# A change to a kernel

A Trainium2 kernel in raw Bass. Each change is traced through the code before it is run; then its result is given, and at the end why.

## The inputs

From the reference program:

~~~python
kernel_name = 'mk_adaln_d2_jaxref_r8_0a9a56'
~~~

The reference program's inputs, by name, type and shape:

~~~text
L0_attn_x: float32 [4, 512, 128]
L0_attn_Wqkv: float32 [384, 128]
L0_attn_Wout: float32 [128, 128]
L0_attn_bout: float32 [128]
L0_ffn_rms_w: float32 [128]
L0_ffn_gate_w: float32 [8, 128]
L0_ffn_W1: float32 [8, 128, 512]
L0_ffn_b1: float32 [8, 512]
L0_ffn_W2: float32 [8, 512, 128]
L0_ffn_b2: float32 [8, 128]
L0_c: float32 [4, 128]
L0_wmod: float32 [128, 768]
L1_attn_past_states: float32 [2, 1, 256, 128]
L1_attn_Wq: float32 [128, 128]
L1_attn_bq: float32 [128]
L1_attn_Wk: float32 [128, 128]
L1_attn_bk: float32 [128]
L1_attn_Wv: float32 [128, 128]
L1_attn_bv: float32 [128]
L1_attn_Wo: float32 [128, 128]
L1_attn_bo: float32 [128]
L1_attn_Wrq: float32 [128, 128]
L1_attn_brq: float32 [128]
L1_attn_Wrk: float32 [128, 128]
L1_attn_brk: float32 [128]
L1_attn_Wrv: float32 [128, 128]
L1_attn_brv: float32 [128]
L1_attn_Wg: float32 [256, 128]
L1_attn_bg: float32 [128]
L1_ffn_Wg: float32 [128, 8]
L1_ffn_W1: float32 [8, 128, 512]
L1_ffn_W3: float32 [8, 128, 512]
L1_ffn_W2: float32 [8, 512, 128]
L1_c: float32 [4, 128]
L1_wmod: float32 [128, 768]
~~~

## The kernel

This version passes the check below. Parts that the changes do not touch are left out, as marked.

~~~python
from contextlib import ExitStack
import concourse.bass as bass
from concourse import mybir
F32 = mybir.dt.float32
F32R = mybir.dt.float32r
BF16 = mybir.dt.bfloat16
I32 = mybir.dt.int32
U32 = mybir.dt.uint32
ALU = mybir.AluOpType
ACT = mybir.ActivationFunctionType
# ... lines 11 to 17 stand in the diff
BR = {"qkv": (0, 384), "o0": (384, 128), "o1": (512, 128), "rq": (640, 128), "rkv": (768, 256), "g": (1024, 128)}
# ... lines 19 to 26 stand in the diff
GROUP_OF = tuple(tuple(g for q in range(3) for g in range(len(GROUPS[l])) if q in GROUPS[l][g]) for l in range(2))
ROWS = tuple(tuple(sum(TILES_OF[q] for q in qs) for qs in GROUPS[l]) for l in range(2))
FULL = tuple((128 * 2 * sum(TILES_OF[:q + 1]) - 127 * E + 127) // 128 for q in range(2))
MOST = (128 * 2 * sum(TILES_OF) + 127 * E) // 128
OLD = (128 * 2 * sum(TILES_OF[:2]) + 127 * E) // 128 - FULL[1]
SLOTS = (tuple(n + E - 1 for n in ROWS[0]), (FULL[0], FULL[1] - FULL[0], MOST - FULL[1]))
OFF = (0, FULL[0], FULL[1])
PER, SPARE = 16, 24
# ... lines 35 to 40 left out
ROW = 132
ST_TAKES = ("mT",)
CLAMPED = "VectorE has bounded the numbers by the last expert or tile before it writes them"
LAG = 2
# ... lines 45 to 51 stand in the diff
ZERO_PARTS = [(0, g, j) for g in range(2) for j in range(0, SLOTS[0][g], 8)] + [(1, 0, E * PER + j) for j in range(0, SPARE, 8)]
L0_UNITS = [("L0", b, b, g) for b in range(NB) for g in range(4)]
L1_SEQ = [("self", 0), ("self", 1), ("rec", 0), ("self", 2), ("rec", 1), ("self", 3), ("rec", 2), ("rec", 3)]
L1_UNITS = [(kind, k, b, g) for k, (kind, b) in enumerate(L1_SEQ) for g in range(4)]
# ... lines 56 to 67 stand in the diff
def in_turn(*gens):
    for g in gens:
        yield from g
def slow(g):
    for _ in g:
# ... lines 73 to 91 left out
def xs_loads(l, c):
    return sum(chunk_tiles(1, k) if l else 1 for k in range(c % 4, c + 1, 4))
# ... lines 94 to 102 stand in the diff
    return next((m for m in range(n - 1, -1, -1) if weight_set(l, m) == weight_set(l, n)), None)
def v_at(g):
    return VG * g - 16 * (g % 2)
def plan():
    order, flags = [], set()
    def do(*phase):
        order.append(phase)
# ... lines 110 to 118 left out
    def prep_qkv(l, b, k):
        do("xh", l, b)
        yield from wait(2)
        do("hT", l, b)
        yield
# ... lines 124 to 130 stand in the diff
            for b in range(NB):
                do("scb", l, b)
# ... lines 133 to 147 left out
        for what in ("Va1", "Kbd2"):
# ... lines 149 to 158 left out
    def qprep(l, u, unit):
        do("ldq", l, u)
        yield
    def front(l, u, unit):
# ... lines 163 to 175 left out
        yield from wait(AFTER_MAX[l])
        do("mT", l, u)
        flags.add(("shifted", l, u))
# ... lines 179 to 185 stand in the diff
            if l == 0:
                for j in range(4):
# ... lines 188 to 212 left out
    def epi0(b):
        do("oT0", b)
        yield
        do("proj0", b)
        if b < 3:
            yield
# ... lines 219 to 234 stand in the diff
        do("gate", b)
        yield
        do("half", b)
# ... lines 238 to 245 left out
    def token_rows(l, b):
        gap = 1 if b == 3 else 2
        yield from ln_stats(f"rows{l}{b}", [b], gap)
        for part in ("rows", "rowsC", "rowsS"):
            do(part, l, b)
            if b < 3 or part == "rowsS":
                yield
        if l == 0:
            do("rms", b)
            yield
            do("rmsum", b)
            yield from wait(gap + 3 if b < 3 else gap)
            do("rmsrec", b)
        yield from wait(3)
        do("rowsT", l, b)
        yield from wait(2 if b < 3 else 1)
        do("logits", l, b)
        yield
    def route(l, q):
# ... lines 265 to 309 left out
        for ph in chain:
# ... lines 311 to 360 left out
        ns, tiles, chunks, where = SLOTS[l][0], TILES[l], CHUNKS[l], CHUNK_OF[l]
# ... lines 362 to 405 left out
    def leftovers():
        for q in (1, 2):
            for n in range(TILES_OF[q]):
                do("gather", 0, q, n)
                yield from wait(2)
        for b in (2, 3):
            yield from wait(6)
            yield from slow(combine(0, b))
        for t in range(4):
            yield
            do("clearRV", t)
            do("clearkst", t)
        do("past1")
    def prep_next():
        while ("sum", 0, 0) not in flags:
            yield
        yield from ln_stats("next", [0], 3)
        do("xh", 1, 0)
# ... lines 424 to 433 stand in the diff
    def past_prep():
        do("past0")
        yield
        do("pastT")
        yield
        for t in range(4):
            do("pastkv", t)
            yield
        do("past2")
    def past_keys():
        for g in range(4):
            do("pastK", g)
            yield from wait((6, 14, 4, 4)[g])
    def modulation(b):
        do("modsgn", 1, b)
        yield
# ... lines 450 to 455 stand in the diff
        hops = (wait(n) for n in HOPS)
        do("oTr", b, k)
        yield from next(hops)
# ... lines 459 to 505 left out
    def wiping():
        for k in range(E):
            do("wipe", k)
            yield from wait(16)
    def pipeline(l, units, prep, fast):
        starts = {}
# ... lines 512 to 518 stand in the diff
            starts.setdefault(step, []).append(slow(g))
        for step, g in fast:
            starts.setdefault(step, []).append(g)
        play(starts)
# ... lines 523 to 532 left out
    do("clear", "Kbd0")
    do("clear", "Kbd1")
# ... lines 535 to 548 stand in the diff
             + [(at["ln", b], ln_stats(f"b{b}", [b], 2)) for b in range(1, NB)] + [(6, constants())],
             [(0, clearing()), (at["route", 0], in_turn(token_rows(0, 0), token_rows(0, 1), route(0, 0))),
              (at["route", 1], in_turn(epi0(2), token_rows(0, 2), route(0, 1))), (at["first"], first_tokens(0)),
              (at["experts"], experts(0)),
# ... lines 553 to 569 stand in the diff
                                 (at["route", 1], in_turn(token_rows(1, 2), route(1, 1))),
# ... lines 571 to 579 stand in the diff
    return ph[0] in ST_TAKES
class Waits:
    def __init__(self, eng):
        self.eng, self.had = eng, {}
    def wait_ge(self, s, v):
        if v > self.had.get(s.name, 0):
            self.eng.wait_ge(s, v)
            self.had[s.name] = v
def program(nc, d):
    with ExitStack() as ctx:
        base = (nc.sbuf_base + 63) // 64 * 64
        top = [base]
        def sem(name):
            return ctx.enter_context(nc.semaphore(name))
        def at(name, shape, dt, off):
            return nc.alloc_sbuf_tensor_at(name, shape, dt, offset=off)
# ... lines 596 to 608 left out
        ident = sb("ident", [128, 128])
# ... lines 610 to 617 stand in the diff
        back8, marks16 = iotas[:, 0:E], iotas[:, 8:24]
        rowno = iotas[:, 64:88]
        mask_off = top[0]
# ... lines 621 to 625 left out
        wo = [sb("wo0", [128, 128])]
        wqkv1_off = top[0]
        wqkv.append(sb("wqkv1", [128, 384]))
        wo.append(sb("wo1", [128, 128]))
# ... lines 630 to 634 left out
        wrq = sb("wrq", [128, 128])
        wrkv = sb("wrkv", [128, 256])
        wg = sb("wg", [128, 2, 128])
# ... lines 638 to 652 left out
        RKT = at("RKT", [128, 4, 512], F32R, fw0)
        QK0 = top[0]
# ... lines 655 to 666 stand in the diff
        Et = [sb(f"Et{i}", [128, 2, 512]) for i in range(4)]
        rv0 = top[0]
# ... lines 669 to 673 left out
        hT = sb("hT", [128, 512])
# ... lines 675 to 682 left out
        oT = sb("oT", [128, 512])
        outs0 = top[0]
        outs = [sb(f"outs{i}", [128, 512]) for i in range(2)]
        kst = at("kst", [128, 4, 512], F32, outs0)
        outT0 = top[0]
        outT = [sb(f"outT{i}", [128, 512]) for i in range(2)]
# ... lines 689 to 704 left out
        ffns = []
# ... lines 706 to 804 left out
        Xd1 = nc.dram_tensor("Xd1", ((E * PER + SPARE) * 128, ROW), F32, kind="Internal").ap()
        Yd = [nc.dram_tensor(f"Yd0{g}", (SLOTS[0][g] * 128, D), F32, kind="Internal").ap() for g in range(2)]
        Dq = [nc.dram_tensor(f"Dq{i}", (H, 32, 512), F32, kind="Internal").ap() for i in range(2)]
        Dk = [nc.dram_tensor(f"Dk{i}", (H, 32, 512), F32, kind="Internal").ap() for i in range(2)]
# ... lines 809 to 813 left out
        units = [L0_UNITS, L1_UNITS]
        def number(*names):
            return {ph: n for n, ph in enumerate(ph for ph in order if ph[0] in names)}
        def before(ph, *names):
            return sum(p[0] in names for p in order[:spot_of[ph]])
# ... lines 819 to 835 left out
        n_split = number("split")
        n_ksplit = {ph: n for n, ph in enumerate(p for p in order if p[0] == "split" and (p[1] == 0 or L1_SEQ[p[3]][0] == "self"))}
# ... lines 838 to 840 left out
        L1_KEYS = [u for u, unit in enumerate(L1_UNITS) if unit[0] != "rec"]
        def earlier(ph, names, same):
            return next((p for p in order[:spot_of[ph]][::-1] if p[0] in names and same(p)), None)
# ... lines 844 to 856 stand in the diff
            return k_staged, 48 * (n_ksplit["split", l, (k, L1_SEQ[k][1])[l], k] + 1)
        def has_keys(l, k):
            return l == 0 or L1_SEQ[k][0] == "self"
# ... lines 860 to 871 stand in the diff
        def filled(ph):
            return n_misc[ph] + 1
        def taken(ph):
            return (dve_took, n_dve[ph] + 1) if by_vector(ph) else (act_took, n_act[ph] + 1)
# ... lines 876 to 887 stand in the diff
        q_high, k_high, q_low, k_low = sem("q_high"), sem("k_high"), sem("q_low"), sem("k_low")
        xs_in = [[sem(f"xs_in{l}{i}") for i in range(4)] for l in range(2)]
        y_stored = [[sem(f"y_stored{l}{i}") for i in range(4)] for l in range(2)]
        scattered = [[sem(f"scattered{l}{g}") for g in range(len(SLOTS[l]))] for l in range(2)]
        gathered = [[sem(f"gathered{l}{b}") for b in range(NB)] for l in range(2)]
        out_stored = sem("out_stored")
        misc_full, act_took, dve_took = sem("misc_full"), sem("act_took"), sem("dve_took")
        mx_full, mx_red = sem("mx_full"), sem("mx_red")
        st_full, exp_done = sem("st_full"), sem("exp_done")
        pv_half, pvs_done = sem("pv_half"), sem("pvs_done")
        hid1_full, hid3_full, y_full = sem("hid1_full"), sem("hid3_full"), sem("y_full")
        silu_done, h_done, y_out = sem("silu_done"), sem("h_done"), sem("y_out")
# ... lines 900 to 903 left out
        norm_done, res_done, comb_done = sem("norm_done"), sem("res_done"), sem("comb_done")
# ... lines 905 to 908 left out
        dve_step, pool_step = sem("dve_step"), sem("pool_step")
        rows_set, squares_done = sem("rows_set"), sem("squares_done")
        z_mc, z_v, z_kbd, z_ones, z_zero = sem("z_mc"), sem("z_v"), sem("z_kbd"), sem("z_ones"), sem("z_zero")
# ... lines 912 to 948 left out
        L0_TILES = len(TILES[0])
# ... lines 950 to 954 left out
        def _(e):
            sp = Waits(e)
            def load(key, out, src):
                e.dma_start(out, src).then_inc(ld[key], 16)
            for ph in order:
                what, a = ph[0], ph[1:]
                if what == "begin":
                    load("x0", x[:, 0:4, :], d["x"][0].rearrange("(t p) n -> p t n", p=128))
                    load("id", ident[:, :], d["ident"])
                    load("brow", brf[:, :], d["brow"])
                    load("cols2", cols2[:, :], d["cols2"])
                    for i in range(2):
# ... lines 967 to 995 stand in the diff
                    n = q_no(l, u)
                    sp.wait_ge(ld[f"rows{k % 2}"], 32)
                    sp.wait_ge(*q_stored(l, k))
                    if n >= NQ:
                        l_, u_ = (0, n - NQ) if n - NQ < 16 else (1, n - NQ - 16)
                        sp.wait_ge(st_full, n_st["st", l_, u_, 3, 3] + 1)
                    if l and 0 < u < NQ:
                        sp.wait_ge(y_full, before(("between",), "output"))
                        sp.wait_ge(comb_done, before(("between",), "combine"))
# ... lines 1005 to 1008 left out
                elif what == "ldk":
                    l, u = a
                    kind, k, b, g = units[l][u]
                    slot = n_ksplit["split", l, b, k] % 2
                    sp.wait_ge(ld[f"rows{slot}"], 32)
                    sp.wait_ge(*k_stored(l, k))
                    if l == 0:
                        if u >= 3:
                            sp.wait_ge(st_full, n_st["st", 0, u - 3, 3, 3] + 1)
                        else:
                            sp.wait_ge(z_kbd, u + 1)
                        for j in range(4):
                            e.dma_start(Kbd[u % 3][32 * j:32 * j + 32, j, :].bitcast(F32), Dk[slot][4 * g + j, :, :]
# ... lines 1022 to 1037 stand in the diff
                    e.dma_start(xh[:, :].rearrange("p (s n) -> p s n", s=4),
                                d["past"].rearrange("q o (c p) n -> p (q o c) n", p=128)).then_inc(ld["past"], 16)
                elif what == "loadx":
# ... lines 1041 to 1043 left out
                    for part in range(g + 1) if l else (g,):
                        sp.wait_ge(scattered[l][part], 16 * ROWS[l][part] * (l + 1))
                    if c % 4 >= 2 or c % 4 and l == 0:
                        sp.wait_ge(pv_half, FFN_PV[l])
# ... lines 1048 to 1056 left out
                    _, ids = nc.values_load_multi_w_load_instructions(
                        ffns[1].ids[0:1, OFF[g] + j:OFF[g] + j + m], engines=[mybir.EngineType.SP], min_val=0,
                        max_val=E * PER + SPARE - 1)
                    for t in range(m):
                        rows = Xd1.rearrange("(s p) n -> p s n", p=128)[:, bass.ds(ids[t], 1), :]
# ... lines 1062 to 1082 left out
            def settle(ins):
                nonlocal steps
                ins.then_inc(pool_step, 1)
                steps += 1
                pool.wait_ge(pool_step, steps)
# ... lines 1088 to 1257 left out
        def _(e):
# ... lines 1259 to 1264 left out
            def load(key, out, src):
                e.dma_start(out, src).then_inc(ld[key], 16)
            def evict(ph, out, func=ACT.Copy, **kw):
                act.wait_ge(misc_full, filled(ph))
                e.activation(out, bank(ph)[:, :], func, **kw).then_inc(act_took, 1)
            for ph in order:
                what, a = ph[0], ph[1:]
# ... lines 1272 to 1277 stand in the diff
                    act.wait_ge(ld["wqkv0"], 16)
                    load("mask", maskw[:, :], d["mask"])
                    load("wm0r", wmod[0][:, 256:768], d["wmod0"][:, 256:768])
# ... lines 1281 to 1296 left out
                elif what == "zeros":
# ... lines 1298 to 1300 left out
                    wide = (D, ROW)[l]
                    e.dma_start((Xd1 if l else Xd0[g]).rearrange("(s p) n -> p s n", p=128)[:, j:j + m, :],
                                zero[:, 0:wide].unsqueeze(1).broadcast_to([128, m, wide])).then_inc(zeroed[l], 16)
                elif what == "wipe":
                    k, = a
                    blank, rows = 128 * E * PER, 128 * PER
# ... lines 1307 to 1321 left out
                elif what == "w1":
                    act.wait_ge(pv_half, 2 * before(ph, "pv"))
                    act.wait_ge(misc_full, before(ph, *MISC))
                    act.wait_ge(comb_done, before(ph, "combine"))
# ... lines 1326 to 1336 stand in the diff
                    if n:
                        act.wait_ge(q_staged, 48 * n)
                    if l == 0:
                        evict(ph, Xq[:, :])
                    else:
                        act.wait_ge(ld["bcol"], 16)
# ... lines 1343 to 1367 left out
                elif what == "mT":
                    l, u = a
                    rows = 64 if units[l][u][0] == "rec" else 32
# ... lines 1371 to 1376 left out
                elif what == "st":
                    l, u, c, j = a
                    s = n_st[ph]
                    q0 = 128 * c if l == 0 else 0
# ... lines 1381 to 1383 left out
                    e.activation(Et[s // 2 % 4][:, j % 2, q0:512], bank(ph)[:, q0:512], ACT.Exp,
                                 scale=SCALE).then_inc(exp_done, 1)
# ... lines 1386 to 1399 left out
                elif what == "outs":
                    b, = a
                    if b >= 2:
                        act.wait_ge(blend_done, n_blend["blend", b - 2, L1_SEQ.index(("rec", b - 2))] + 1)
                    else:
                        act.wait_ge(misc_full, filled(("pastK", 3)))
                    evict(ph, outs[b % 2][:, :])
                elif what == "outT":
# ... lines 1408 to 1414 stand in the diff
                    l, b = a
                    gone = oT_let_go(ph)
                    if gone is not None:
                        act.wait_ge(gone[0], gone[1])
                    if l == 0:
                        act.wait_ge(ld["rms"], 16)
# ... lines 1421 to 1508 left out
        def _(e):
# ... lines 1510 to 1518 left out
            def turn(src, n=4):
                for t in range(n):
                    ins = nc.tensor.transpose(bank(ph)[:, t * 128:(t + 1) * 128], src(t), ident[:, :])
                ins.then_inc(misc_full, 1)
# ... lines 1523 to 1538 left out
            for ph in order:
# ... lines 1540 to 1546 left out
                if what == "modcol":
                    l, = a
                    pe.wait_ge(sc_done, 1)
                    pe.wait_ge(ld[f"wm{l}"], 16)
                    for i in range(2):
                        ins = nc.tensor.matmul(bank(ph)[:, 4 * i:4 * i + 4], wmod[l][:, i * 128:(i + 1) * 128],
                                               sc[:, 4 * l:4 * l + 4], start=True, stop=True)
# ... lines 1554 to 1559 stand in the diff
                    l, b = a
                    pe.wait_ge(scb_done, n_scb["scb", l, b] + 1)
                    pe.wait_ge(ld[("wm0r", "wm1")[l]], 16)
                    nc.tensor.matmul(bank(ph)[:, :], scb[:, 4 * l + b, :], wmod[l][:, 256:768],
                                     start=True, stop=True).then_inc(misc_full, 1)
                elif what == "hT":
                    l, b = a
# ... lines 1567 to 1572 stand in the diff
                    pe.wait_ge(ld[f"wqkv{l}"], 16)
                    n0 = 0 if what == "pq" else 128
                    nc.tensor.matmul(bank(ph)[:, :], wqkv[l][:, n0:n0 + 128], hT[:, :], start=True, stop=True).then_inc(misc_full, 1)
# ... lines 1576 to 1587 left out
                elif what == "mT":
                    l, u = a
                    pe.wait_ge(mcol_done, n_mcol["mcol", l, u] + 1)
                    nc.tensor.transpose(bank(ph)[:, 0:128], Mc[l][u % 2][:, :], ident[:, :]).then_inc(misc_full, 1)
                elif what == "mx":
                    l, u, t, j = a
                    kind, k, b, g = units[l][u]
                    n = 128 * (t + 1) if l == 0 else 512
                    r = slice(32 * j, 32 * j + 32) if l else slice(0, 128)
                    pe.wait_ge(*q_ready(l, u))
                    if kind == "rec":
# ... lines 1599 to 1605 stand in the diff
                elif what == "st":
                    l, u, c, j = a
# ... lines 1608 to 1614 stand in the diff
                elif what in ("pva", "pv"):
                    l, u, c = a
                    kind, k, b, g = units[l][u]
                    rec = kind == "rec"
                    cols = slice(128 * c, 512) if l == 0 else slice(0, 256) if what == "pva" else slice(256, 512)
                    first, done = c == 0 and (rec or g % 2 == 0), c == 3 and (rec or g % 2 == 1)
                    if first:
                        pe.wait_ge(pvs_done, before(ph, "fin"))
# ... lines 1623 to 1651 left out
                elif what == "proj0":
                    pe.wait_ge(*taken(("oT0", a[0])))
                    pe.wait_ge(ld["wo0"], 16)
                    project([oT], [wo[0][:, :]], "o0")
                elif what == "outs":
                    b, = a
                    pe.wait_ge(*taken(("oT1", b, L1_SEQ.index(("self", b)))))
                    pe.wait_ge(ld["wo1"], 16)
# ... lines 1660 to 1667 stand in the diff
                    pe.wait_ge(ld["wrq"], 16)
                    nc.tensor.matmul(bank(ph)[:, :], wrq[:, :], outT[b % 2][:, :], start=True, stop=True).then_inc(misc_full, 1)
                elif what == "gate":
                    b, = a
                    pe.wait_ge(*taken(("oTr", b, L1_SEQ.index(("rec", b)))))
                    pe.wait_ge(ld["wg"], 16)
# ... lines 1674 to 1769 left out
        def _(e):
# ... lines 1771 to 1773 left out
            def step(ins):
                nonlocal steps
                ins.then_inc(dve_step, 1)
                steps += 1
            def settle():
                dve.wait_ge(dve_step, steps)
# ... lines 1780 to 1787 left out
            def high(dst, src):
                return e.tensor_scalar(dst.bitcast(I32), src.bitcast(I32), HI, None, ALU.bitwise_and)
# ... lines 1790 to 1796 left out
            for ph in order:
# ... lines 1798 to 1872 left out
                elif what == "hT" and by_vector(ph):
                    l, b = a
                    hT_free(ph)
                    dve.wait_ge(modcol_done, l + 1)
# ... lines 1877 to 1882 stand in the diff
                    dve.wait_ge(*taken(("pq", l, b, k) if has_keys(l, k) else ("rq", b, k)))
                    if n:
                        dve.wait_ge(q_staged, 48 * n)
                        high(hq[:, :], Xq[:, :]).then_inc(q_high, 1)
                    else:
                        high(hq[:, :], Xq[:, :]).then_inc(q_high, 1)
                        dve.wait_ge(q_high, 1)
                        e.tensor_tensor(Xq[:, :], Xq[:, :], hq[:, :], ALU.subtract).then_inc(q_low, 1)
# ... lines 1891 to 1900 left out
                elif what == "mx":
                    l, u, t, j = a
                    kind, k, b, g = units[l][u]
# ... lines 1904 to 2074 left out
                        e.tensor_tensor(r["both"][:, :, :], r["hot0"][:, :, :], r["hot1"][:, :, :], ALU.add).then_inc(hot_done, 1)
# ... lines 2076 to 2087 left out
                    e.tensor_copy(r["rank"][:, :, :], bank(ph)[:, 0:8 * nt].rearrange("p (n e) -> p n e", e=E)).then_inc(dve_took, 1)
# ... lines 2089 to 2100 left out
                    step(e.tensor_tensor(r["rank"][:, :, :], r["rank"][:, :, :], r["carry"][:, :, 0:nt].rearrange("p e n -> p n e"), ALU.add))
# ... lines 2102 to 2399 left out
def kernel(**inputs):
# ... lines 2401 to 2409 left out
    arrays = {
# ... lines 2411 to 2417 left out
        "iotas": np.tile(np.concatenate([8 - np.arange(8), 128 * np.arange(16), np.arange(40), 128 * np.arange(24) + 1]).astype(np.float32), (128, 1))
        + (np.arange(88)[None, :] >= 64).astype(np.float32) * q[:, None].astype(np.float32),
# ... lines 2420 to 2426 stand in the diff
        "b2": np.tile(a["L0_ffn_b2"].reshape(1, -1), (128, 1)),
        "wqkv0": a["L0_attn_Wqkv"].T,
# ... lines 2429 to 2439 left out
        "gatew1": a["L1_ffn_Wg"],
        "L1W1": a["L1_ffn_W1"],
# ... lines 2442 to 2447 stand in the diff
        host["in_" + name] = np.ascontiguousarray(v)
        aps[name] = nc.dram_tensor("in_" + name, v.shape, mybir.dt.from_np(v.dtype), kind="ExternalInput").ap()
# ... lines 2450 to 2453 left out
~~~

## The check

Each version is built for the chip and then run in the instruction-level simulator with its race detector on. The run must end, and the outputs must be finite and agree with the reference within bounds. A version can fail by a data race, a semaphore race, a deadlock, NaN or inf, wrong values, a read of memory that it has not written, or a refusal by the build. The simulator fills memory that was never written with NaN and refuses most reads of bytes that still belong to an earlier tile.

## Change 1, to the kernel above

~~~diff
--- before.py
+++ after.py
@@ -11,7 +11,7 @@
 AX = mybir.AxisListType
 NB, NT, D, H, DH = 4, 16, 128, 16, 8
 F, E = 512, 8
-NQ = 4
+NQ, NK = 4, 4
 SCALE = DH ** -0.5
 HI = -4096
 VG, VW = 144, 576
@@ -19,8 +19,8 @@
 NBR = 1152
 NW, LEAD = 5, 3
 NRING, NST = 4, 3
-KPREP, QPREP, FRONT, BACK = (3, 4), 0, (10, 12), (34, 36)
-AFTER_MAX, FINISH = (2, 3), (2, 5)
+KPREP, QPREP, FRONT, BACK = (3, 1), (0, 2), (10, 12), (35, 40)
+AFTER_MAX, FINISH = (2, 2), (2, 3)
 PARTS = ((0, 1), (2,), (3,))
 TILES_OF = tuple(4 * len(bs) for bs in PARTS)
 GROUPS = (((0,), (1, 2)), ((0,), (1,), (2,)))
@@ -45,7 +45,7 @@
 HOPS = (1, 1, 0, 2, 0, 0, 1, 3, 0, 0, 1, 1, 1, 0)
 SENDS = (1, 1, 1)
 LAST_USE = (15, 27)
-WARM = (8, 6, 3, 24)
+WARM = (8, 6, 3, 12, 14)
 EARLY = tuple(range(1, NW))
 AHEAD = ()
 NA, NF = len(AHEAD), 4
@@ -56,12 +56,12 @@
 TILES = [[(g, j) for g in range(len(SLOTS[l])) for j in range(SLOTS[l][g])] for l in range(2)]
 CHUNKS = [[(g, j) for g in range(len(SLOTS[l])) for j in range(0, SLOTS[l][g], 4)] for l in range(2)]
 CHUNK_OF = [{(g, j): (CHUNKS[l].index((g, j // 4 * 4)), j % 4) for g, j in TILES[l]} for l in range(2)]
-STEPS0 = {("qkv", 1): 40, ("qkv", 2): 104, ("qkv", 3): 168, ("epi", 0): 106, ("epi", 1): 170, ("ln", 1): 16, ("ln", 2): 72,
+STEPS0 = {("qkv", 1): 34, ("qkv", 2): 98, ("qkv", 3): 162, ("epi", 0): 106, ("epi", 1): 170, ("ln", 1): 16, ("ln", 2): 72,
           ("ln", 3): 136, ("route", 0): 186, ("route", 1): 234, ("route", 2): 296, "first": 240, "experts": 295, "next": 296}
-STEPS1 = {("self", 1): 41, ("rec", 0): 111, ("self", 2): 169, ("rec", 1): 239, ("self", 3): 297, ("rec", 2): 367, ("rec", 3): 431,
+STEPS1 = {("self", 1): 35, ("rec", 0): 112, ("self", 2): 163, ("rec", 1): 239, ("self", 3): 291, ("rec", 2): 367, ("rec", 3): 434,
           ("blend", 0): 263, ("blend", 1): 391, ("blend", 2): 503, ("rows", 0): 331, ("route", 0): 406, ("route", 1): 522,
-          ("route", 2): 556, "weights": 424, "past": 59, ("ln", 1): 22, ("ln", 2): 148, ("ln", 3): 276, ("mod", 0): 100,
-          ("mod", 1): 124, ("mod", 2): 148, ("mod", 3): 172, "wipe": 60, "keys": 92, "first": 480, "experts": 550}
+          ("route", 2): 560, "weights": 430, "weights2": 250, "past": 59, ("ln", 1): 22, ("ln", 2): 148, ("ln", 3): 276, ("mod", 0): 100,
+          ("mod", 1): 124, ("mod", 2): 148, ("mod", 3): 172, "wipe": 60, "keys": 84, "first": 480, "experts": 554}
 def wait(n):
     for _ in range(n):
         yield
@@ -94,9 +94,7 @@
 def ones_ahead(ph):
     if ph[0] != "mx" or ph[1] == 0:
         return 0
-    if ph[2] < 2:
-        return 2 if ph[4] % 2 == 0 else 0
-    return 0
+    return (3, 1)[ph[2]] if ph[2] < 2 and ph[4] % 2 == 0 else 0
 def weight_set(l, n):
     return n % NW if l == 0 or n < NF else (0, 1, 4, 2, 3)[(n - NF) % NW]
 def had_set(l, n):
@@ -124,7 +122,11 @@
         for what in ("pq", "pk", "vp", "split"):
             do(what, l, b, k)
             yield
-        do("stage", l, b, k)
+        yield from stage(l, b, k)
+    def stage(l, b, k):
+        for piece in range(6 if l == 0 or L1_SEQ[k][0] == "self" else 3):
+            do("stage", l, b, k, piece)
+            yield
     def constants():
         yield from wait(6)
         for l in range(2):
@@ -179,7 +181,7 @@
         yield
         do("mput", l, u)
     def normal(l, u):
-        yield from wait(FINISH[l] if (l, u) != (1, 31) else 0)
+        yield from wait(FINISH[l] if (l, u) not in ((0, 15), (1, 31)) else 0)
         do("norm", l, u)
     def back(l, u, unit, starts, at):
         for c in range(4):
@@ -219,16 +221,17 @@
         do("add0", b)
     def epi_self(b, k, k2):
         do("oT1", b, k)
+        yield from wait(3)
+        do("outT", b)
+        yield from wait(3)
+        do("rq", b, k2)
         yield from wait(2)
+        do("split", 1, b, k2)
+        yield from wait(2)
+        for _ in stage(1, b, k2):
+            yield from wait(2)
         do("outs", b)
-        yield from wait(2)
-        do("outT", b)
-        yield from wait(2)
-        do("rq", b, k2)
         yield
-        do("split", 1, b, k2)
-        yield
-        do("stage", 1, b, k2)
     def epi_rec(b, k):
         do("oTr", b, k)
         yield
@@ -424,10 +427,12 @@
         yield from wait(2)
         do("hT", 1, 0)
         yield
-        for what in ("pq", "pk", "vp", "split"):
+        for what in ("pq", "pk", "split"):
             do(what, 1, 0, 0)
             yield
-        do("stage", 1, 0, 0)
+        do("vp", 1, 0, 0)
+        for _ in stage(1, 0, 0):
+            pass
         yield
         do("ldq", 1, 0)
         do("ldk", 1, 0)
@@ -450,6 +455,9 @@
         do("modabs", 1, b)
     def layer1_weights():
         do("w1")
+        yield
+    def layer1_weights2():
+        do("w1b")
         yield
     def last_batch():
         b, k, q, tag = 3, 7, 2, "rows13"
@@ -512,7 +520,7 @@
         for u, unit in enumerate(units):
             if u:
                 starts.setdefault(16 * u + KPREP[l], []).append(kprep(l, u, unit))
-                starts.setdefault(16 * u + QPREP, []).append(qprep(l, u, unit))
+                starts.setdefault(16 * u + QPREP[l], []).append(qprep(l, u, unit))
             starts.setdefault(16 * u + FRONT[l], []).append(front(l, u, unit))
             starts.setdefault(16 * u + BACK[l], []).append(back(l, u, unit, starts, 16 * u + BACK[l]))
         for step, g in prep:
@@ -535,14 +543,17 @@
     do("hT", 0, 0)
     do("warm", 2)
     do("brow", 1)
-    for what in ("pq", "pk", "vp", "split"):
+    do("k0")
+    do("q0")
+    for what in ("pq", "pk", "vp"):
         do(what, 0, 0, 0)
     do("warm", 3)
-    do("stage", 0, 0, 0)
+    do("k0put")
+    do("split", 0, 0, 0)
+    for _ in stage(0, 0, 0):
+        pass
     do("brow", 2)
     do("brow", 3)
-    do("ldq", 0, 0)
-    do("ldk", 0, 0)
     at = STEPS0
     pipeline(0, L0_UNITS, [(at["qkv", b], prep_qkv(0, b, b)) for b in range(1, NB)]
              + [(at["epi", b], epi0(b)) for b in range(2)]
@@ -553,17 +564,18 @@
               (at["route", 2], in_turn(epi0(3), token_rows(0, 3), route(0, 2))),
               (at["next"], prep_next())])
     do("between")
+    do("warm", 4)
     where = {s: k for k, s in enumerate(L1_SEQ)}
-    at, prep = STEPS1, []
+    at, prep, fast = STEPS1, [], []
     for k, (kind, b) in enumerate(L1_SEQ):
         if k:
-            prep.append((at[kind, b], epi_self(b, where["self", b], k) if kind == "rec" else prep_qkv(1, b, k)))
+            (fast if kind == "rec" else prep).append((at[kind, b], epi_self(b, where["self", b], k) if kind == "rec" else prep_qkv(1, b, k)))
         if kind == "rec" and b < 2:
             prep.append((at["blend", b], epi_rec(b, k)))
-    prep += [(at["rows", 0], token_rows(1, 0)), (at["weights"], layer1_weights()), (at["past"], past_prep())]
+    prep += [(at["rows", 0], token_rows(1, 0)), (at["weights"], layer1_weights()), (at["weights2"], layer1_weights2()), (at["past"], past_prep())]
     prep += [(at["ln", b], ln_stats(f"late{b}", [b], 3)) for b in range(1, NB)]
     prep += [(at["mod", b], modulation(b)) for b in range(NB)]
-    pipeline(1, L1_UNITS, prep, [(4, leftovers()), (at["wipe"], wiping()), (at["keys"], past_keys()),
+    pipeline(1, L1_UNITS, prep, fast + [(4, leftovers()), (at["wipe"], wiping()), (at["keys"], past_keys()),
                                  (at["route", 0], in_turn(slow(token_rows(1, 1)), route(1, 0))),
                                  (at["first"], first_tokens(1)), *((k, ahead(n)) for n, k in enumerate(AHEAD)),
                                  (at["blend", 2], slow(epi_rec(2, 6))),
@@ -571,9 +583,9 @@
                                  (at["experts"], experts(1)), (at["route", 2], last_batch())])
     do("end")
     return order
-MISC = {"modcol", "modrow", "hT", "pq", "pk", "vp", "mT", "norm", "oT0", "proj0", "oT1", "outs", "outT", "rq", "oTr",
+MISC = {"modcol", "modrow", "hT", "k0", "q0", "pq", "pk", "vp", "mT", "norm", "oT0", "proj0", "oT1", "outs", "outT", "rq", "oTr",
         "gate", "rowsT", "logits", "rank", "getx", "pastT", "pastkv", "pastK"}
-VECTOR_TAKES = {"modcol", "norm", "proj0", "logits", "rank", "pastkv"}
+VECTOR_TAKES = {"modcol", "k0", "q0", "norm", "proj0", "logits", "rank", "pastkv"}
 def by_vector(ph):
     return ph[0] in VECTOR_TAKES or ph == ("hT", 0, 0)
 def beside_st(ph):
@@ -610,8 +622,8 @@
         tri = sb("tri", [128, 128])
         joined = {n: at(f"joined{n}", [128, E, n + 1], F32, top[0] + 32 * 5 * (n // 8)) for n in (4, 8)}
         top[0] += 512
-        rmsh = at("rmsh", [128, 5], F32, top[0] + 32)
-        rmsw, half, bcol = rmsh[:, 0:1], rmsh[:, 1:2], rmsh[:, 2:5]
+        rmsh = at("rmsh", [128, 6], F32, top[0] + 32)
+        rmsw, half, bcol = rmsh[:, 0:1], rmsh[:, 1:2], rmsh[:, 2:6]
         cols2 = sb("cols2", [2, 2])
         onesM = sb("onesM", [128, 128])
         iotas = sb("iotas", [128, 88])
@@ -655,12 +667,15 @@
         qk1 = QK0 + 16640
         va0 = top[0] = qk1 + 16640
         Xq, hq, Xk, hk = (at(name, [128, 512], F32, QK0 + 2048 * i) for i, name in enumerate(("Xq", "hq", "Xk", "hk")))
+        u0 = at("u0", [128, 264], F32, QK0 + 10240)
+        U0k, U0q, T0 = (at(name, [128, 512], F32, qk1 + 2048 * i) for i, name in enumerate(("U0k", "U0q", "T0")))
+        K0 = at("K0", [128, 512], F32R, qk1 + 6144)
         Mc = [[at(f"Mc{l}{i}", [128, 128], F32, (QK0 + 8192, qk1)[l] + 512 * i) for i in range(2)] for l in range(2)]
         Ms = [[at(f"Ms{l}{i}", [64, 128], F32, (QK0 + 8192, qk1)[l] + 1024 + 512 * i) for i in range(2)] for l in range(2)]
         Va = [sb(f"Va{i}", [128, 4, VW]) for i in range(2)]
         kbd0 = top[0]
         Kbd = [sb(f"Kbd{i}", [128, 4, 512], F32R) for i in range(3)]
-        KT = [at(f"KT{i}", [128, 512], F32R, kbd0 + 2048 * i) for i in range(3)]
+        KT = [at(f"KT{i}", [128, 512], F32R, kbd0 + 2048 * i) for i in range(NK)]
         modB = [[sb(f"modB0{b}", [128, 512]) for b in range(NB)], modB1]
         qa0 = top[0]
         Qs = [sb(f"Qs{i}", [128, 512], F32R) for i in range(NQ)]
@@ -844,13 +859,15 @@
         def q_no(l, u):
             return 16 * l + u
         def q_ready(l, u):
-            return q_in[q_no(l, u) % NQ], 16 * (q_no(l, u) // NQ + 1)
+            n = q_no(l, u)
+            return (q_in[n % NQ], 16 * (n // NQ + (n % NQ > 0))) if n else taken(("q0",))
         def m_ready(l, u):
-            return m_in[u % 2], 64 * (q_no(l, u) // 2 + 1)
+            return m_in[u % 2], sum(64 if units[k][v][0] == "rec" else 32 for k in range(l + 1)
+                                    for v in range(u % 2, u + 1 if k == l else 16, 2))
         def k_ready(l, u):
             if l == 0:
-                return kbd_in[u % 3], 64 * (u // 3 + 1)
-            return kt_in[u % 3], 16 * sum(v <= u and v % 3 == u % 3 for v in L1_KEYS)
+                return (kbd_in[u % 3], 64 * (u // 3 + (u % 3 > 0))) if u else (k0_put, 4)
+            return kt_in[u % NK], 16 * sum(v <= u and v % NK == u % NK for v in L1_KEYS)
         def q_stored(l, k):
             return q_staged, 48 * (n_split["split", l, (k, L1_SEQ[k][1])[l], k] + 1)
         def k_stored(l, k):
@@ -860,12 +877,12 @@
         def mc_cols(l, u, M_):
             kind = units[l][u][0]
             if kind == "rec":
-                both = M_[:, 0:64].rearrange("p (j past two t) -> p t j past two", j=4, past=2, two=2)
+                both = M_[:, 0:64].rearrange("p (past two j t) -> p t j past two", j=4, past=2, two=2)
                 return both[:, :, :, :, 0], both[:, :, :, :, 1]
-            both = M_[:, 0:32].rearrange("p (j two t) -> p t j two", j=4, two=2)
+            both = M_[:, 0:32].rearrange("p (two j t) -> p t j two", j=4, two=2)
             return both[:, :, :, 0], both[:, :, :, 1]
         def keys_let_go(u):
-            had = [v for v in L1_KEYS if v < u and v % 3 == u % 3]
+            had = [v for v in L1_KEYS if v < u and v % NK == u % NK]
             return st_full, n_st[("st", 1, had[-1], 3, 3) if had else ("st", 0, 15, 3, 3)] + 1
         def last_max(l, u):
             return n_mx["mx", l, u, 3, (3, 1)[l]] + 1
@@ -876,12 +893,13 @@
         def bank(ph):
             return st[n_bank[ph] % NST] if ph in n_bank else ring[n_ring[ph] % NRING]
         names = ("c", "wm0", "wm0r", "wm1", "x0", "x1", "x2", "x3", "id", "mask", "wqkv0", "wo0", "brow", "cols2", "tri", "iotas",
-                 "rows0", "rows1", "bcol", "gw0", "rms", "wqkv1", "wo1", "wrq", "wrkv", "gw1", "wg", "w1", "w2", "b2", "l1w1", "l1w3", "l1w2",
+                 "rows0", "rows1", "bcol", "u0", "gw0", "rms", "wqkv1", "wo1", "wrq", "wrkv", "gw1", "wg", "w1", "w2", "b2", "l1w1", "l1w3", "l1w2",
                  "past")
         ld = {k: sem("ld_" + k) for k in names}
         zeroed, wiped = [sem(f"zeroed{l}") for l in range(2)], sem("wiped")
         kbd_in = [sem(f"kbd_in{i}") for i in range(3)]
-        kt_in = [sem(f"kt_in{i}") for i in range(3)]
+        kt_in = [sem(f"kt_in{i}") for i in range(NK)]
+        u0_in, k0_put = sem("u0_in"), sem("k0_put")
         q_in = [sem(f"q_in{i}") for i in range(NQ)]
         m_in = [sem(f"m_in{i}") for i in range(2)]
         q_staged, k_staged = sem("q_staged"), sem("k_staged")
@@ -967,29 +985,26 @@
                         for n, rows in enumerate((Dq, Dk)):
                             load(f"rows{i}", rows[i][:, 24:32, :], d["rows8"][n])
                 elif what == "stage":
-                    l, b, k = a
-                    n, slot = n_split["split", l, b, k], k % 2
-                    if n >= 2:
-                        for i in range(NQ):
-                            sp.wait_ge(q_in[i], 16 * (n - 1))
-                    sp.wait_ge(q_high, n + 1)
-                    for piece in (0, 2):
-                        e.dma_start(Dq[slot][:, 8 * piece:8 * piece + 8, :], hq[:, :]).then_inc(q_staged, 16)
-                    sp.wait_ge(q_low, n + 1)
-                    e.dma_start(Dq[slot][:, 8:16, :], Xq[:, :]).then_inc(q_staged, 16)
-                    if has_keys(l, k):
-                        n = n_ksplit["split", l, b, k]
-                        slot = n % 2
-                        if n >= 2:
-                            m = n - 2
-                            l_, k_ = next(p[1::2] for p in n_ksplit if n_ksplit[p] == m)
-                            for g in range(4):
-                                sp.wait_ge(*k_ready(l_, 4 * k_ + g))
+                    l, b, k, piece = a
+                    sp_ = ("split", l, b, k)
+                    of = n_split if piece < 3 else n_ksplit
+                    n = of[sp_]
+                    if n >= 2 and piece % 3 == 0:
+                        had = next(p for p in of if of[p] == n - 2)
+                        for g in range(4):
+                            sp.wait_ge(*(q_ready if piece < 3 else k_ready)(had[1], 4 * had[3] + g))
+                    if piece in (0, 1):
+                        sp.wait_ge(q_high, n + 1)
+                        e.dma_start(Dq[k % 2][:, 16 * piece:16 * piece + 8, :], hq[:, :]).then_inc(q_staged, 16)
+                    elif piece == 2:
+                        sp.wait_ge(q_low, n + 1)
+                        e.dma_start(Dq[k % 2][:, 8:16, :], Xq[:, :]).then_inc(q_staged, 16)
+                    elif piece in (3, 4):
                         sp.wait_ge(k_high, n + 1)
-                        for piece in (0, 1):
-                            e.dma_start(Dk[slot][:, 8 * piece:8 * piece + 8, :], hk[:, :]).then_inc(k_staged, 16)
+                        e.dma_start(Dk[n % 2][:, 8 * piece - 24:8 * piece - 16, :], hk[:, :]).then_inc(k_staged, 16)
+                    else:
                         sp.wait_ge(k_low, n + 1)
-                        e.dma_start(Dk[slot][:, 16:24, :], Xk[:, :]).then_inc(k_staged, 16)
+                        e.dma_start(Dk[n % 2][:, 16:24, :], Xk[:, :]).then_inc(k_staged, 16)
                 elif what == "ldq":
                     l, u = a
                     kind, k, b, g = units[l][u]
@@ -1022,16 +1037,15 @@
                                         ).then_inc(kbd_in[u % 3], 16)
                     else:
                         sp.wait_ge(*keys_let_go(u))
-                        e.dma_start(KT[u % 3][:, :].bitcast(F32), Dk[slot][4 * g:4 * g + 4, :, :].rearrange("j r n -> (j r) n")
-                                    ).then_inc(kt_in[u % 3], 16)
+                        e.dma_start(KT[u % NK][:, :].bitcast(F32), Dk[slot][4 * g:4 * g + 4, :, :].rearrange("j r n -> (j r) n")
+                                    ).then_inc(kt_in[u % NK], 16)
                 elif what == "mput":
                     l, u = a
                     wide = 4 if units[l][u][0] == "rec" else 2
                     q = Qs[q_no(l, u) % NQ]
                     sp.wait_ge(*taken(("mT", l, u)))
-                    for j in range(4):
-                        e.dma_start(q[32 * j + 24:32 * j + 24 + wide, :].bitcast(F32),
-                                    Ms[l][u % 2][4 * wide * j:4 * wide * j + 4 * wide, :]).then_inc(m_in[u % 2], 16)
+                    for m in range(wide):
+                        e.dma_start(q[24 + m:128:32, :].bitcast(F32), Ms[l][u % 2][16 * m:16 * m + 16, :]).then_inc(m_in[u % 2], 16)
                 elif what == "past0":
                     p = earlier(ph, ("hT",), lambda p: True)
                     sp.wait_ge(misc_full, filled(p))
@@ -1272,6 +1286,7 @@
                 if what == "begin":
                     e.dma_start(cT[:, :], d["cT"]).then_inc(ld["c"], 16)
                     e.dma_start(wmod[0][:, 0:256], d["wmod0"][:, 0:256]).then_inc(ld["wm0"], 16)
+                    load("u0", u0[:, :], d["u0"])
                     e.dma_start(wqkv[0][:, :], d["wqkv0"]).then_inc(ld["wqkv0"], 16)
                     act.wait_ge(ld["c"], 16)
                     e.activation(sc[:, :], cT[:, :], ACT.Silu).then_inc(sc_done, 1)
@@ -1326,11 +1341,27 @@
                     B = ffns[1]
                     load("l1w1", B.W1[:, :, :], d["L1W1"].rearrange("e p f -> p e f"))
                     load("l1w3", B.W3[:, :, :], d["L1W3"].rearrange("e p f -> p e f"))
+                elif what == "w1b":
+                    act.wait_ge(misc_full, before(ph, *MISC))
+                    act.wait_ge(comb_done, before(ph, "combine"))
+                    B = ffns[1]
                     load("l1w2", B.W2[:, :, :, :].rearrange("p e c n -> p (e c) n"),
                          d["L1W2"].rearrange("e (c p) n -> p (e c) n", p=128))
                 elif what == "modrow":
                     l, b = a
                     evict(ph, modB[l][b][:, :])
+                elif what == "k0":
+                    act.wait_ge(misc_full, filled(ph))
+                    e.activation(U0k[:, :], bank(ph)[:, :], ACT.Identity, scale=u0[:, 259:260], bias=u0[:, 260:261]).then_inc(u0_in, 1)
+                elif what == "q0":
+                    act.wait_ge(misc_full, filled(ph))
+                    e.activation(U0q[:, :], bank(ph)[:, :], ACT.Copy, scale=u0[:, 257:258]).then_inc(u0_in, 1)
+                elif what == "k0put":
+                    act.wait_ge(z_kbd, 1)
+                    act.wait_ge(*taken(("k0",)))
+                    for j in range(2):
+                        s = slice(32 * j, 32 * j + 32)
+                        e.activation(Kbd[0][s, j, :], K0[s, :], ACT.Copy).then_inc(k0_put, 1)
                 elif what in ("pq", "rq"):
                     l, b, k = a if what == "pq" else (1, *a)
                     n = n_split["split", l, b, k]
@@ -1408,7 +1439,10 @@
                     b, = a
                     if b >= 2:
                         act.wait_ge(misc_full, filled(("gate", b - 2)))
-                    evict(ph, outT[b % 2][:, :])
+                    else:
+                        act.wait_ge(misc_full, filled(("pastK", 3)))
+                    act.wait_ge(ld["bcol"], 16)
+                    evict(ph, outT[b % 2][:, :], ACT.Identity, bias=bcol[:, 3:4])
                 elif what == "gate":
                     evict(ph, oT[:, :], ACT.Tanh, scale=0.5)
                 elif what == "rowsT":
@@ -1554,6 +1588,8 @@
                     ins.then_inc(misc_full, 1)
                 elif what == "warm":
                     pe.wait_ge(z_ones, 1)
+                    if a[0] == 4:
+                        pe.wait_ge(h_done, L0_TILES)
                     for _ in range(WARM[a[0]]):
                         nc.tensor.matmul(pv[:, 0:128], onesM[:, :], onesM[:, :], start=True, stop=True)
                 elif what == "modrow":
@@ -1567,6 +1603,11 @@
                     pe.wait_ge(ld["id"], 16)
                     pe.wait_ge(xh_done, n_xh["xh", l, b] + 1)
                     turn(lambda t: xh[:, t * 128:(t + 1) * 128])
+                elif what in ("k0", "q0"):
+                    pe.wait_ge(*taken(("hT", 0, 0)))
+                    pe.wait_ge(ld["u0"], 16)
+                    n0 = 128 if what == "k0" else 0
+                    nc.tensor.matmul(bank(ph)[:, :], u0[:, n0:n0 + 128], hT[:, :], start=True, stop=True).then_inc(misc_full, 1)
                 elif what in ("pq", "pk"):
                     l, b, k = a
                     pe.wait_ge(*taken(("hT", l, b)))
@@ -1599,7 +1640,7 @@
                         keys = RKT[r, g, :]
                         pe.wait_ge(*taken(("pastK", g)))
                     else:
-                        keys = KT[u % 3][r, :] if l else Kbd[u % 3][r, j, :]
+                        keys = KT[u % NK][r, :] if l else Kbd[u % 3][r, j, :]
                         pe.wait_ge(*k_ready(l, u))
                     nc.tensor.matmul(bank(ph)[:, 0:n], Qs[q_no(l, u) % NQ][r, t * 128:(t + 1) * 128], keys[:, 0:n],
                                      start=True, stop=True).then_inc(mx_full, 1)
@@ -1608,7 +1649,7 @@
                     kind, k, b, g = units[l][u]
                     q0 = 128 * c if l == 0 else 0
                     r = slice(32 * j, 32 * j + 32) if l else slice(0, 128)
-                    keys = RKT[r, g, :] if kind == "rec" else KT[u % 3][r, :] if l else Kbd[u % 3][:, j, :]
+                    keys = RKT[r, g, :] if kind == "rec" else KT[u % NK][r, :] if l else Kbd[u % 3][:, j, :]
                     pe.wait_ge(*m_ready(l, u))
                     nc.tensor.matmul(bank(ph)[:, q0:512], keys[:, c * 128:(c + 1) * 128], Qs[q_no(l, u) % NQ][r, q0:512],
                                      start=True, stop=True).then_inc(st_full, 1)
@@ -1660,8 +1701,9 @@
                     project([oT], [wo[1][:, :]], "o1")
                 elif what == "outT":
                     b, = a
-                    pe.wait_ge(*taken(("outs", b)))
-                    turn(lambda t: outs[b % 2][:, t * 128:(t + 1) * 128])
+                    pe.wait_ge(*taken(("oT1", b, L1_SEQ.index(("self", b)))))
+                    pe.wait_ge(ld["wo1"], 16)
+                    nc.tensor.matmul(bank(ph)[:, :], wo[1][:, :], oT[:, :], start=True, stop=True).then_inc(misc_full, 1)
                 elif what == "rq":
                     b, k2 = a
                     pe.wait_ge(*taken(("outT", b)))
@@ -1877,6 +1919,23 @@
                     dve.wait_ge(misc_full, filled(ph))
                     e.tensor_scalar(hT[:, :], bank(ph)[:, :], modT[l][:, 1, b:b + 1], modT[l][:, 0, b:b + 1],
                                     ALU.mult, ALU.add).then_inc(dve_took, 1)
+                elif what in ("k0", "q0"):
+                    dve.wait_ge(misc_full, filled(ph))
+                    dve.wait_ge(u0_in, 1 if what == "k0" else 2)
+                    settle()
+                    step(high(T0[:, :], bank(ph)[:, :]))
+                    settle()
+                    if what == "k0":
+                        e.scalar_tensor_tensor(K0[:, :], T0[:, :], u0[:, 258:259], U0k[:, :], ALU.mult, ALU.add).then_inc(dve_took, 1)
+                        dve.wait_ge(*taken(ph))
+                    else:
+                        e.scalar_tensor_tensor(Qs[0][:, :], T0[:, :], u0[:, 256:257], U0q[:, :], ALU.mult, ALU.add).then_inc(dve_took, 1)
+                        dve.wait_ge(*taken(ph))
+                elif what == "k0put":
+                    dve.wait_ge(z_kbd, 1)
+                    for j in range(2, 4):
+                        s = slice(32 * j, 32 * j + 32)
+                        e.tensor_copy(Kbd[0][s, j, :], K0[s, :]).then_inc(k0_put, 1)
                 elif what == "split":
                     l, b, k = a
                     n = n_split[ph]
@@ -2420,7 +2479,7 @@
         "cols2": np.eye(2, dtype=np.float32),
         "rows8": np.stack([np.zeros((16, 8, 512), np.float32),
                            np.tile(np.where(np.arange(8) < 2, -1.0, 0.0).astype(np.float32)[None, :, None], (16, 1, 512))]),
-        "bcol": np.stack([a["L1_attn_bq"], a["L1_attn_bk"], a["L1_attn_brq"]], axis=1),
+        "bcol": np.stack([a["L1_attn_bq"], a["L1_attn_bk"], a["L1_attn_brq"], a["L1_attn_bo"]], axis=1),
         "brow": np.tile(np.concatenate([a["L1_attn_bq"], a["L1_attn_bk"], a["L1_attn_bv"], a["L0_attn_bout"],
                                         a["L1_attn_bo"], a["L1_attn_brq"], a["L1_attn_brk"], a["L1_attn_brv"],
                                         a["L1_attn_bg"]]), (2, 1)),
@@ -2442,6 +2501,14 @@
         "L1W3": a["L1_ffn_W3"],
         "L1W2": a["L1_ffn_W2"],
     }
+    rows = np.arange(128) % 32
+    kind = np.where(rows < 24, rows // 8, 3)
+    wide = 8 * (np.arange(128) // 32) + rows % 8
+    def signs(low):
+        return [np.where(kind == 3, 0.0, np.where(kind == low, -1.0, 1.0)), (kind == low).astype(np.float64)]
+    wt = a["L0_attn_Wqkv"].T
+    arrays["u0"] = np.concatenate([wt[:, wide], wt[:, 128 + wide]] + [c.astype(np.float32)[:, None] for c in (
+        *signs(1), *signs(2), np.where((rows == 24) | (rows == 25), -1.0, 0.0), *[np.zeros(128)] * 3)], axis=1)
     nc = bacc.Bacc("TRN2", target_bir_lowering=False, num_devices=1)
     host, aps = {}, {}
     for name, v in arrays.items():
~~~

### Trace

1. Hunks in order.
- `NK = 4`; new QPREP, KPREP, BACK, FINISH, WARM, STEPS0 and STEPS1; `ones_ahead` gives 3 or 1.
- `stage` becomes 6 or 3 pieces. `epi_self` is reordered and moved to the fast list. `prep_next` runs split before vp.
- `w1` is cut into `w1` and `w1b`.
- The start adds k0, q0 and k0put, and drops ldq and ldk of unit 0. Warm 4 is added.
- MISC and VECTOR_TAKES gain k0 and q0. `rmsh` becomes 6 wide.
- New SBUF names: u0, U0k, U0q, T0, K0. KT has four slots.
- `q_ready`, `m_ready`, `k_ready`, `mc_cols` and `keys_let_go` change. New semaphores: u0_in, k0_put, kt_in[3], ld u0.
- `mput` uses stepped partitions. outT is a direct matmul with bias `bcol[:, 3:4]`. Host data gains u0 and a bcol column.

2. Bytes of the new names. u0 is 264*4 = 1056 bytes at QK0+10240. Ms[0] ends at QK0+8192+1024+1024 = QK0+10240, so they touch without overlap, and u0 ends below QK0+16640. U0k, U0q, T0 and K0 fill qk1+0 to qk1+8192. Mc[1] and Ms[1] also lie at qk1, but layer 1 uses them. Does an early clear of Mc[1] meet U0k? The clearing lines are left out, so this stays a risk and not a finding. KT takes 4*2048 = 8192 bytes, exactly Kbd[0]. `rmsh` takes 24 bytes from top+32; cols2 takes 8 bytes at top. Whether `sb` rounds to 64 is not printed, but the old 20 bytes relied on the same gap, and 24 still end at +56.

3. Host columns. `signs(1)` gives column 256 = -1 for kind 1, 0 for kind 3, else 1, and column 257 = 1 for kind 1. So Q rows are high, bank-high = low, high, 0. Stage puts hq in rows 0:8 and 16:24 and Xq in 8:16, the same layout. `signs(2)` gives K rows high, high, low; column 260 adds -1 in rows 24 and 25, as rows8 does. `wide` = 8j + r%8 names heads 0..3, unit 0's group. The count is 256+2+2+1+3 = 264.

4. k0 and q0 in flight. PE waits for hT taken and ld u0, then increments misc_full. ACT reads the bank and increments u0_in. VectorE waits u0_in 1 (then 2) before `high(T0, bank)`, so two engines never read one bank together. Could q0 overwrite T0 under k0's read? `dve.wait_ge(*taken(ph))` follows k0's last instruction. The read of T0 after its write has `settle()`. The pointer columns of u0 are ordered by ld u0, then misc_full, then u0_in. The only PSUM tensor operand is in `high`; the later one reads SBUF tensors, all starting at partition 0. Legal.

5. k0put. ACT copies j = 0,1 after z_kbd 1 and k0 taken; VectorE copies j = 2,3 after its own wait on k0 and z_kbd 1. Four increments meet `(k0_put, 4)`, the whole total, so no partial count can pass. Kbd[0] is next overwritten by ldk of unit 3, behind st_full of unit 0.

6. Load counts. Unit 0 is no longer loaded: n=4 waits q_in[0] for 16*(1+0) = 16, its first load; n=5 waits 32, its second. Keys: u=3 waits 64 on kbd_in[0], u=4 waits 128 on kbd_in[1]. Both agree.

7. mput. Layer 0 sends 2 DMAs, 32 per unit; rec sends 4, 64. `m_ready(0,2)` = 64, and `m_ready(1,0)` = 8*32+32 = 288. These match. Column index is (m, j, t), so Ms rows 16m..16m+15 hold (j,t), landing at partitions 24+m+32j in t blocks of 128. For m=3 the slice is 27, 59, 91, 123, four rows. The partition step is in dim 0. Both sides hold 2048 elements.

8. Stage pieces. n=2: `had` is split (0,0,0); it waits on q_ready of units 0..3, where g=0 is q0's count and the others are loads issued earlier by SP. For n=4 it is units 8..11. Pieces 0,1,2 make 48 on q_staged; the next split waits 48*n before rewriting hq, so increments of two splits cannot mix at a wait.

9. Are stages placed before the loads that wait on them? rec 0: oT1 112, outT 115, rq 118, split 120, pieces 122,124,126; ldq of unit 8 at 130. rec 3: split 442, last piece 448; ldq of unit 28 at 450. Self preps: if `slow` takes two steps per yield, 34+24 = 58 against 64, and 35+24 = 59 against 65. The body of `slow` is left out.

10. Does oT1 precede its norms? Unit 3: back at 88, 16 steps to 104, and with FINISH 3 the norm stands at 111, below 112. Unit 23: 408+23 = 431, below 434. Blend 2: unit 27 gives 495, below 503.

11. Layer norm lead: ln 1 at 22 to xh at 35 leaves 13 steps, where 19 stood. With `slow` at two steps, gaps of 1, 1 and 3 make 10, tight. `ln_stats` is left out, so it cannot be closed fully.

12. outT. `wo[1]` as lhsT and oT as rhs give the transposed projection, and bcol column 3 is L1 bo per partition, so the value equals the old turned outs. kst shares these bytes; ACT now waits `filled(("pastK", 3))`. That phase is at 84+6+14+4 = 108, before 115, so no cycle. outs(b) ends at start+16: 255 before blend 0 at 263, 383 before 391, 450 before 503, so oT is still the self result. For b=2, outT waits gate 0, placed long before.

13. Key ring. `keys_let_go` with four slots: u=4 waits st of unit 0, u=12 of unit 4; the first four wait st of (0,15). kt_in counts match the same modulo.

14. Warm 4 writes pv[:,0:128] after `h_done` of all L0 tiles. Layer 0's attention reads of pv precede these through norm and routing; where the FFN puts its hidden values and outputs is left out. `w1b` moves W2 to step 250 without a pv_half wait; what W2 overlays is left out too, though misc_full and comb_done are waited.

15. Weighing: no printed line shows a fault. The riskiest new access is U0k at qk1 and the Qs[0] write read by mx, the latter closed by `taken(("q0",))`. Remaining doubt lies in the overlays of qk1 and of W2, where an unordered access would be the likeliest failure, and in the tight ln lead. The forecast is a pass.

Verdict before the run: it passes the check (chance of passing: 66 in 100).

### Result

The version passed the check. It also gave the right result on a Trainium2 chip.

## Why change 1 passed

A near version failed with a data race:

~~~text
PsumBankConflict: PSUM bank conflict (core 0): DVE READ(ring2) and the earlier Activation READ(ring2) both use PSUM bank 3, partitions 0-31, and nothing orders them: the earlier instruction is Activation instruction #17 and engine DVE is only synchronized with Activation instructions through #5.
Prior Instruction I-2519 : ACT Activation wait:S[misc_full]>=3 out=[dt.float32@U0k_94_set:[[512, 128], [1, 512]]] in=[dt.float32@ring2_set:[[512, 128], [1, 512]], dt.float32@u0_93_set+260:[[264, 128], [1, 1]], dt.float32@u0_93_set+259:[[264, 128], [1, 1]], 0] func=ActivationFunctionType.Identity  update:S[u0_in]++1
[cut]
~~~

From that version to this one:

~~~diff
--- before.py
+++ after.py
@@ -1922,8 +1922,8 @@
                 elif what in ("k0", "q0"):
                     dve.wait_ge(misc_full, filled(ph))
+                    dve.wait_ge(u0_in, 1 if what == "k0" else 2)
                     settle()
                     step(high(T0[:, :], bank(ph)[:, :]))
                     settle()
-                    dve.wait_ge(u0_in, 1 if what == "k0" else 2)
                     if what == "k0":
                         e.scalar_tensor_tensor(K0[:, :], T0[:, :], u0[:, 258:259], U0k[:, :], ALU.mult, ALU.add).then_inc(dve_took, 1)
~~~

The easiest place to break is the first unit's k0 and q0. One matmul result in a ring bank is read by two engines: ACT does `e.activation(U0k[:, :], bank(ph)[:, :], ...)` and VectorE does `high(T0[:, :], bank(ph)[:, :])`. Both become ready on the same `misc_full` count, and `misc_full` orders neither read against the other. `dve.wait_ge(u0_in, 1 if what == "k0" else 2)` stands before `high`. ACT increments `u0_in` on the activations themselves, k0 before q0, so count 1 means k0's read is finished and count 2 means q0's is too.

The near version had that wait after `high`, where it protected the later use of U0k or U0q but not the read of the bank by `high`. Its message names this pair: DVE READ(ring2) against Activation READ(ring2), PSUM bank 3, with the ACT instruction writing `U0k` and updating `u0_in`.

The deciding rule is the bank conflict of two reads. The message states it, and the Trainium skill's PSUM page agrees: ScalarE and VectorE reads of one bank and quadrant at the same time raise `PSUM_COLLISION` and mostly return wrong data. The near version on a chip: not run. In both versions the `u0_in` wait stands before the `scalar_tensor_tensor` that increments `dve_took`, so `dve_took` stands for both readers when the ring bank is refilled; the move changes only the order of the two reads.

The trace in hindsight. Step 4 decided it: it put the `u0_in` wait ahead of `high` and stated that "two engines never read one bank together". That is the fault of the near version. Step 15 did not rank this bank among the riskiest accesses, although it was the one that broke nearby. The counts in steps 5 to 8 recompute: 4 on `k0_put`, 16 and 32 on `q_in`, 64 and 128 on `kbd_in`, 288 for `m_ready(1,0)`, 48 on `q_staged`. Steps 2, 9, 10, 11 and 14 rested partly on left-out lines. The passes in the simulator and on the chip settle, for this version, the doubts about the overlay at qk1, the place of W2 and the short lead in step 11.

To carry over. When a change gives one PSUM bank a second reading engine, check that a wait on the first reader's completion stands before the second engine's read of the bank, not merely before it uses the first reader's result.
